# A change to a kernel

A Trainium2 kernel in Tile. Each change is traced through the code before it is run; then its result is given, and at the end why.

## The inputs

From the reference program:

~~~python
kernel_name = 'mk_sandwich_d1_jaxref_r4_d6f964'
~~~

The reference program's inputs, by name, type and shape:

~~~text
L0_attn_x: float32 [4, 1024, 256]
L0_attn_ln1_g: float32 [256]
L0_attn_ln1_b: float32 [256]
L0_attn_wq: float32 [256, 256]
L0_attn_wk: float32 [256, 256]
L0_attn_wv: float32 [256, 256]
L0_attn_wo: float32 [256, 256]
L0_attn_bo: float32 [256]
L0_attn_ln2_g: float32 [256]
L0_attn_ln2_b: float32 [256]
L0_attn_w_ff1: float32 [256, 1024]
L0_attn_b_ff1: float32 [1024]
L0_attn_w_ff2: float32 [1024, 256]
L0_attn_b_ff2: float32 [256]
L0_attn_w_d: float32 [256, 256]
L0_attn_b_d: float32 [256]
L0_ffn_norm_w: float32 [256]
L0_ffn_w1: float32 [1024, 256]
L0_ffn_w3: float32 [1024, 256]
L0_ffn_w2: float32 [256, 1024]
L0_ffn_gate_w: float32 [8, 256]
L0_ffn_a1: float32 [8, 16, 256]
L0_ffn_b1: float32 [8, 1024, 16]
L0_ffn_a3: float32 [8, 16, 256]
L0_ffn_b3: float32 [8, 1024, 16]
L0_ffn_a2: float32 [8, 16, 1024]
L0_ffn_b2: float32 [8, 256, 16]
~~~

## The kernel

This version passes the check below. Parts that the changes do not touch are left out, as marked.

~~~python
from contextlib import ExitStack
import concourse.bass as bass
import concourse.tile as tile
from concourse import mybir
from concourse.masks import make_identity, make_upper_triangular
from concourse._compat import with_exitstack
F32 = mybir.dt.float32
U32 = mybir.dt.uint32
I32 = mybir.dt.int32
AF = mybir.ActivationFunctionType
ALU = mybir.AluOpType
AX = mybir.AxisListType
P = 128
D = 256
DC = D // P
HEADS, DH = 4, 64
FF = 1024
FC = FF // P
E, R = 8, 16
SCALING = 2.0
QK_SCALE = DH ** -0.25
NB, NTOK = 4, 1024
TB = 4
HT = TB // 2
BLK = TB * P
BPB = NTOK // BLK
NBLK = NB * BPB
HALF = P // 2
QUOTA = (4 * BLK, BLK, BLK)
REST = sum(QUOTA)
ROWS = REST + NBLK * BLK - min(QUOTA) + P
RW = 262
R_LO, R_HI, R_W, R_ID, R_SC, R_SH = range(D, D + 6)
ORDER = (
# ... lines 35 to 38 left out
V_LN1G, V_LN1B, V_LN2G, V_LN2B, V_BFF2, V_NORM, V_BFF1 = 0, 2, 4, 6, 8, 10, 12
# ... lines 40 to 63 left out
):
    nc = tc.nc
    PSUM = bass.MemoryType.PSUM
    wp = ctx.enter_context(tc.tile_pool(name="wp", bufs=1))
    sm = ctx.enter_context(tc.tile_pool(name="sm", bufs=2))
    xp = ctx.enter_context(tc.tile_pool(name="xp", bufs=3))
    sp = ctx.enter_context(tc.tile_pool(name="sp", bufs=2))
    bp = ctx.enter_context(tc.tile_pool(name="bp", bufs=1))
    x1p = ctx.enter_context(tc.tile_pool(name="x1p", bufs=2))
    gp = ctx.enter_context(tc.tile_pool(name="gp", bufs=4))
    qp = ctx.enter_context(tc.tile_pool(name="qp", bufs=2))
    mp1 = ctx.enter_context(tc.tile_pool(name="mp1", bufs=1))
    mp2 = ctx.enter_context(tc.tile_pool(name="mp2", bufs=2))
    ps = ctx.enter_context(tc.tile_pool(name="ps", bufs=2, space=PSUM))
    phh = ctx.enter_context(tc.tile_pool(name="phh", bufs=2, space=PSUM))
    pyy = ctx.enter_context(tc.tile_pool(name="pyy", bufs=1, space=PSUM))
    dr = ctx.enter_context(tc.tile_pool(name="dr", bufs=1, space=bass.MemoryType.DRAM))
    rows = dr.tile([ROWS, RW], F32, tag="rows", name="rows")
    kept = dr.tile([NBLK * BLK, RW], F32, tag="kept", name="kept")
    ident = wp.tile([P, P], F32, tag="ident", name="ident")
    make_identity(nc, ident)
    ones = wp.tile([P, P], F32, tag="ones", name="ones")
    nc.gpsimd.memset(ones, 1.0)
    neghalf = wp.tile([P, 2 * TB], F32, tag="neghalf", name="neghalf")
    nc.gpsimd.memset(neghalf, -0.5)
    eidx = wp.tile([P, E, R], F32, tag="eidx", name="eidx")
# ... lines 90 to 92 left out
    eidx_b = eidx_f.unsqueeze(1).to_broadcast([P, TB, P])
    eidx_h = eidx_f.rearrange("p (h r) -> p h r", h=2)
    before = wp.tile([P, P], F32, tag="before", name="before")
    make_upper_triangular(nc, before, 1.0, diag=False)
    quota = wp.tile([P, 3, HT], F32, tag="quota", name="quota")
    second = wp.tile([P, 3, HT], F32, tag="second", name="second")
    origin = wp.tile([P, 3, HT], F32, tag="origin", name="origin")
# ... lines 100 to 103 left out
    full = wp.tile([P, 2 * BPB, 3], F32, tag="full", name="full")
    wants = sorted({(after, n) for _, _, after, n in ORDER if any(n)})
    for k, (_, n) in enumerate(wants):
        for c in range(3):
            nc.gpsimd.memset(full[:, k, c : c + 1], float(n[c]))
    count = wp.tile([P, 3], F32, tag="count", name="count")
    short = wp.tile([P, 3], F32, tag="short", name="short")
    nc.gpsimd.memset(count, 0.0)
    nc.gpsimd.memset(short, 0.0)
    number = wp.tile([P, TB], F32, tag="number", name="number")
    nc.gpsimd.iota(number, pattern=[[1, TB]], base=0, channel_multiplier=TB,
                   allow_small_or_imprecise_dtypes=True)
    flank = wp.tile([P, 2], F32, tag="flank", name="flank")
    nc.gpsimd.memset(flank[0:HALF, 0:1], -1.0)
    nc.gpsimd.memset(flank[0:HALF, 1:2], 1.0)
    nc.gpsimd.memset(flank[HALF:P, 0:1], 1.0)
    nc.gpsimd.memset(flank[HALF:P, 1:2], 0.0)
    cbds = []
    for c in range(DC):
        t = wp.tile([P, P], F32, tag=f"cbd{c}", name=f"cbd{c}")
        nc.gpsimd.memset(t, 0.0)
        cbds.append(t)
    xts = {}
    def tokens(ap, i):
        return ap[i * BLK : (i + 1) * BLK, :].rearrange("(p t) d -> p t d", t=TB)
    def load_x(i):
        xt = xp.tile([P, TB, RW], F32, tag="x", name=f"x_{i}")
        nc.sync.dma_start(out=xt[:, :, 0:D], in_=tokens(x, i))
        xts[i] = xt
    def load_w(eng, src, shape, name, pattern=None, **kw):
        t = wp.tile(shape, F32, tag=name, name=name)
        eng.dma_start(out=t, in_=src.rearrange(pattern, **kw) if pattern else src)
        return t
# ... lines 137 to 143 left out
    wff2_s = mp1.tile([P, FC, D], F32, tag="actA", name="wff2_s")
# ... lines 145 to 153 left out
    b3_s = load_w(nc.sync, b3, [P, FF], "b3_s")
    a2_s = load_w(nc.sync, a2, [P, FC, P], "a2_s", "(c p) f -> p c f", p=P)
    w2_s = load_w(nc.sync, w2, [P, FC, D], "w2_s", "(c p) f -> p c f", p=P)
    b2_s = load_w(nc.sync, b2, [P, D], "b2_s")
    none = mp1.tile([P, BLK], F32, tag="kz", name="none")
    nc.gpsimd.memset(none, float(NBLK * BLK))
    nc.sync.dma_start(
        out=rows[0 : NBLK * BLK, :].rearrange("(p n) d -> p n d", p=P),
        in_=none[:, 0:RW].unsqueeze(1).to_broadcast([P, NBLK * TB, RW]),
    )
    free = {"V": 0.0, "A": 0.0, "G": 0.0}
    pe, idle = [0.0], [0.0]
    homes = [(ps, "ps"), (ps, "ps"), (phh, "ph"), (phh, "ph"), (pyy, "py")]
    slots, last = [0.0] * len(homes), [0]
    def now():
        return pe[0] / 2400.0 + idle[0]
    def plan(engine, cost, after):
        free[engine] = max(free[engine], now(), after) + cost
        return free[engine] + 0.1
    def V(cost, after=0.0):
        return plan("V", cost, after)
    def A(cost, after=0.0):
        return plan("A", cost, after)
    def G(cost, after=0.0):
        return plan("G", cost, after)
    def calm():
        return free["V"] - 0.5
    def psum(name):
        last[0] = slots.index(min(slots))
        slots[last[0]] = 1e9
        pool, tag = homes[last[0]]
        if tag == "ps":
            return ps.tile([P, BLK], F32, tag=tag, name=name)
        return pool.tile([P, 2, BLK], F32, tag=tag, name=name)[:, 0, :]
    def read_out(end, slot=None):
        slots[last[0] if slot is None else slot] = end
        return end
    def blk(shape, tag, name):
        return bp.tile(shape, F32, tag=tag, name=name)
    def small(shape, tag, name, bufs=None):
        return sm.tile(shape, F32, tag=tag, name=name, **({"bufs": bufs} if bufs else {}))
    def mm(out_, lhsT, rhs, start, stop, **kw):
        pe[0] += 4 * max(rhs.shape[-1], 64) * min(lhsT.shape[0], lhsT.shape[-1], P) // P
        nc.tensor.matmul(out_, lhsT=lhsT, rhs=rhs, start=start, stop=stop, **kw)
    def flip(out_, in_):
        pe[0] += 2 * P
        nc.tensor.transpose(out_, in_, ident)
    def vcol(v, c):
        return vec[:, v + c : v + c + 1]
    def tiles(name, n=TB):
        return (small([P, n, 6], "st", f"st_{name}", 8),
                small([P, n, 2], f"mv{name[:2]}", f"mv_{name}", 6))
    def stats(t, st, mv, js, after=0.0, o=0):
        for j in js:
            nc.vector.bn_stats(out=st[:, j - o, :], in_=t[:, j, 0:D])
            nc.vector.bn_aggr(out=mv[:, j - o, :], in_=st[:, j - o, :])
            end = V(0.57, after)
        return end
    def rsqrt(mv, eps, name, after=0.0):
        n = mv.shape[1]
        a = small([P, n], "rsa", f"rsa_{name}", 8)
        r = small([P, n], "rs", f"rs_{name}", 8)
        nc.vector.tensor_scalar(a, mv[:, :, 1], eps, None, ALU.add)
        nc.gpsimd.tensor_tensor(r, a, neghalf[:, 0:n], ALU.pow)
        return a, r, G(1.1, V(0.15, after))
    def rsqrt2(mv, eps, eps2, name, tag, after=0.0):
        n = mv.shape[1]
        a = small([P, 2, n], "r2a", f"r2a_{name}", 6)
        q = small([P, n], "r2q", f"r2q_{name}", 6)
        r = small([P, 2, n], tag, f"r2_{name}", 6)
        nc.vector.tensor_scalar(a[:, 0, :], mv[:, :, 1], eps, None, ALU.add)
        nc.vector.reciprocal(q, a[:, 0, :])
        nc.vector.tensor_tensor(q, q, mv[:, :, 1], ALU.mult)
        nc.vector.tensor_scalar(a[:, 1, :], q, eps2, None, ALU.add)
        nc.gpsimd.tensor_tensor(
            r.rearrange("p a t -> p (a t)"), a.rearrange("p a t -> p (a t)"),
            neghalf[:, 0 : 2 * n], ALU.pow,
        )
        return r, G(1.1 if n < TB else 1.65, V(0.6, after))
    def less_mean(mv, r, name):
        m = small([P, mv.shape[1]], "lm", f"lm_{name}", 8)
        nc.vector.scalar_tensor_tensor(m, mv[:, :, 0], -1.0, r, ALU.mult, ALU.mult)
        return m, V(0.15)
    def normalize(dst, src, mv, r, lm, lm_end, who, o=0):
        ends = []
        for k, w in enumerate(who):
            j = o + k
            if w == "V":
# ... lines 242 to 253 left out
    def transposed(src, name, evacuate):
        for c in range(DC):
            pt = psum(f"pt_{name}_{c}")
            for j in range(TB):
                flip(pt[:, j * P : (j + 1) * P], src[:, j, c * P : (c + 1) * P])
            evacuate(c, pt)
            end = read_out(A(0.7, now() + 0.2))
            yield end if c == DC - 1 else 0.0
    wff2d_s = wp.tile([P, FC, D], F32, tag="wff2d", name="wff2d")
    bff1_s = wp.tile([P, FC], F32, tag="bff1", name="bff1")
    cs_s = wp.tile([P, D], F32, tag="cs", name="cs")
# ... lines 265 to 285 left out
    def prepare_ff():
# ... lines 287 to 289 left out
        wff2T = mp1.tile([P, DC, FF], F32, tag="actB", name="wff2T")
# ... lines 291 to 335 left out
    def front(i):
        b, h = divmod(i, BPB)
        def new(what, shape):
            pool, tag = {
                "z": (x1p, "x1"), "hT": (bp, "h2T"), "q": (mp1, "copy"), "k0": (gp, "g"),
                "k1": (gp, "g"),
            }[what] if i == 1 else (bp, what)
            return pool.tile(shape, F32, tag=tag, name=f"{what}_{i}")
# ... lines 344 to 359 left out
        hT = new("hT", [P, DC, BLK])
        def to_h(c, pt):
            nc.scalar.activation(
                hT[:, c, :], pt, AF.Identity, bias=vcol(V_LN1B, c), scale=vcol(V_LN1G, c)
            )
        yield from transposed(z, f"h{i}", to_h)
        q = new("q", [P, TB, D])
        for jj in range(0, TB, 2):
# ... lines 368 to 434 left out
        qT = qp.tile([P, DC, BLK], F32, tag="qT", name=f"qT_{i}")
        qTs[i] = qT
        def to_q(c, pt):
            nc.scalar.copy(qT[:, c, :], pt)
        for _ in transposed(q, f"q{i}", to_q):
            yield 0.0
        kt = new("q", [P, TB, D])
        for jj in range(0, TB, 2):
# ... lines 443 to 456 left out
        if h == 0:
            kz = mp1.tile([P, DC, D], F32, tag="kz", name=f"kz_{b}")
# ... lines 459 to 471 left out
        zk = mix = mp1.tile([P, DC, D], F32, tag="mix", name=f"mix_{b}")
        pt = psum(f"pzk_{b}")
# ... lines 474 to 502 left out
    def middle(i):
        xt, qT, mix = xts[i], qTs[i], mixes[i // BPB]
        mv, r = norms[i]
        x1 = x1p.tile([P, TB, D], F32, tag="x1", name=f"x1_{i}")
# ... lines 507 to 509 left out
        for jj in range(0, TB, 2):
# ... lines 511 to 531 left out
        h2T = blk([P, DC, BLK], "h2T", f"h2T_{i}")
        def to_h2(c, pt):
            nc.scalar.copy(h2T[:, c, :], pt)
        yield from transposed(x1, f"h2_{i}", to_h2)
        yield lambda: i > 0 or once.done
        y = x1
        W = BLK // 2
        for hf in range(2):
            ts = slice(hf * W, (hf + 1) * W)
            gs = []
            for fp in range(FC // 2):
                pf = psum(f"pf_{i}_{hf}_{fp}")
                g = gp.tile([P, BLK], F32, tag="g", name=f"g_{i}_{hf}_{fp}")
# ... lines 545 to 590 left out
    def tail(i, hf, y, mv, e):
# ... lines 592 to 594 left out
        _, r, e = rsqrt(mv, 1e-5, f"y_{u}", e)
# ... lines 596 to 610 left out
        W = BLK // 2
        gT = mp1.tile([P, DC, W], F32, tag="gT", name=f"gT_{u}")
        pt = psum(f"pt_t{u}")
# ... lines 614 to 631 left out
        at = sm.tile([P, HT, 8], U32, tag="at", name=f"at_{u}")
# ... lines 633 to 638 left out
        nc.scalar.activation(th, th, AF.Tanh, scale=0.5)
# ... lines 640 to 645 left out
        kind = small([P, 3, HT], "kind", f"kind_{u}")
# ... lines 647 to 671 left out
        V(0.4)
        row = small([P, 3, HT], "row", f"row_{u}")
        nc.vector.tensor_tensor(row, rank, second, ALU.is_ge)
        nc.vector.scalar_tensor_tensor(row, row, 256.0, rank, ALU.mult, ALU.add)
        nc.vector.tensor_tensor(row, row, origin, ALU.add)
        over = small([P, 3, HT], "over", f"over_{u}")
        past = small([P, 3, HT], "past", f"past_{u}")
        nc.vector.tensor_tensor(over, rank, quota, ALU.is_ge)
        nc.vector.tensor_tensor(past, rank, quota, ALU.subtract)
        nc.vector.tensor_scalar(past, past, 0.0, None, ALU.max)
        rest = small([P, HT], "rest", f"rest_{u}")
        nc.vector.tensor_reduce(rest, past.rearrange("p c t -> p t c"), AX.X, ALU.add)
        nc.vector.tensor_scalar(rest, rest, float(REST), None, ALU.add)
        nc.vector.tensor_tensor(past, rest.unsqueeze(1).to_broadcast([P, 3, HT]), row, ALU.subtract)
        nc.vector.tensor_tensor(past, past, over, ALU.mult)
        nc.vector.tensor_tensor(row, row, past, ALU.add)
        nc.vector.tensor_tensor(row, row, kind, ALU.mult)
        nc.vector.tensor_reduce(rest, row.rearrange("p c t -> p t c"), AX.X, ALU.add)
        to = sm.tile([P, HT], I32, tag="to", name=f"to_{u}")
        nc.vector.tensor_copy(to, rest)
        e = V(1.6)
        for j in range(HT):
            scatter(rows, to[:, j : j + 1], xt[:, o + j, :], ROWS - 1, "rows")
        nc.sync.dma_start(out=tokens(kept, i)[:, ts, :], in_=xt[:, ts, :])
        stored[i] = stored.get(i, 0) + 1
        if stored[i] == 2:
            routed[i] = G(2.2, e) + 3.0
            for k, (after, _) in enumerate(wants):
                if after == i:
                    lack = small([P, 3], "lack", f"lack_{i}")
                    nc.vector.tensor_tensor(lack, count, full[:, k, :], ALU.is_lt)
                    nc.vector.tensor_tensor(short, short, lack, ALU.max)
                    V(0.15)
        else:
            G(2.2, e)
    def normed(dst, row, end, js=range(TB)):
        ends = []
        for j in js:
            sc, sh = row[:, j, R_SC : R_SC + 1], row[:, j, R_SH : R_SH + 1]
            if j % 2 == 0:
                nc.vector.tensor_scalar(dst[:, j, :], row[:, j, 0:D], sc, sh, ALU.mult, ALU.add)
                ends.append(V(0.41, end))
            else:
                nc.scalar.activation(dst[:, j, :], row[:, j, 0:D], AF.Identity, bias=sh, scale=sc)
                ends.append(A(0.6, end))
        return max(ends)
    def scatter(dst, at, src, last_row, group):
        ins = nc.gpsimd.indirect_dma_start(
            out=dst[:, :], out_offset=bass.IndirectOffsetOnAxis(ap=at, axis=0), in_=src,
            in_offset=None, bounds_check=last_row, oob_is_err=False,
        ).ins
        if group in groups:
            tc.declare_no_dep(ins, group=group, reason="no two of these rows are the same")
        groups.add(group)
        tc.add_to_no_dep_group(group, ins)
    groups = set()
    moe, taken, ended = {}, set(), set()
    def prepare(n, kind, src):
        row = sp.tile([P, TB, RW], F32, tag="row", name=f"row_{n}")
        nc.sync.dma_start(out=row, in_=src)
        yield now() + 3.0
        u0 = mp2.tile([P, 2, BLK], F32, tag="u0", name=f"u0_{n}")
        t = u0.rearrange("p a n -> p (a n)").rearrange("p (t d) -> p t d", d=D)
        e = normed(t, row, 0.0)
        to = sm.tile([P, TB], I32, tag="back", name=f"back_{n}")
        nc.vector.tensor_scalar(to, row[:, :, R_ID], 0.0, float(NBLK * BLK), ALU.max, ALU.min)
        V(0.15)
        yield e
        tT = mp2.tile([P, DC, BLK], F32, tag="tT", name=f"tT_{n}")
        def to_t(c, pt):
            nc.scalar.activation(tT[:, c, :], pt, AF.Copy, scale=vcol(V_NORM, c))
        yield from transposed(t, f"s{n}", to_t)
        yield calm()
        m0 = mp2.tile([P, BLK], F32, tag="m0", name=f"m0_{n}")
        m1 = mp2.tile([P, BLK], F32, tag="m1", name=f"m1_{n}")
        wt = mp2.tile([P, BLK], F32, tag="wt", name=f"wt_{n}")
        sel = m1.rearrange("p (t r) -> p t r", r=P)
        if kind == "LU":
            for j in range(TB):
                nc.vector.tensor_tensor(
                    sel[:, j, :].rearrange("p (h r) -> p h r", h=2), eidx_h,
                    row[:, j, R_LO : R_HI + 1].unsqueeze(2).to_broadcast([P, 2, HALF]),
                    ALU.is_equal,
                )
                e = V(0.24)
        elif kind == "H":
            for k in range(2):
                for j in range(2):
                    nc.vector.tensor_tensor(
                        sel[:, 2 * k + j, :].rearrange("p (h r) -> p h r", h=2), eidx_h,
                        row[:, j : TB : 2, R_LO + k : R_LO + k + 1].to_broadcast([P, 2, HALF]),
                        ALU.is_equal,
                    )
                    e = V(0.24)
        else:
            nc.vector.tensor_tensor(
                sel, eidx_b, row[:, :, R_LO : R_LO + 1].to_broadcast([P, TB, P]), ALU.is_equal
            )
            e = V(0.69)
        yield e
        pm = psum(f"pm_{n}")
        for j in range(TB):
            flip(pm[:, j * P : (j + 1) * P], sel[:, j, :])
        nc.scalar.activation(m0, pm, AF.Copy, scale=SCALING)
        e = read_out(A(0.6, now() + 0.2))
        yield 0.0
        if kind == "G":
            nc.vector.tensor_tensor(
                sel, eidx_b, row[:, :, R_HI : R_HI + 1].to_broadcast([P, TB, P]), ALU.is_equal
            )
            yield V(0.69)
            pm = psum(f"pm1_{n}")
            for j in range(TB):
                flip(pm[:, j * P : (j + 1) * P], sel[:, j, :])
            nc.scalar.activation(m1, pm, AF.Copy, scale=SCALING)
            e = read_out(A(0.6, now() + 0.2))
            yield 0.0
        def weights():
            pm = psum(f"pmw_{n}")
            for j in range(TB):
                flip(pm[:, j * P : (j + 1) * P], row[:, j, R_W : R_W + 1].to_broadcast([P, P]))
            nc.scalar.copy(wt, pm)
            if kind == "LU":
                nc.scalar.activation(m1, pm, AF.Identity, bias=flank[:, 1:2], scale=flank[:, 0:1])
                A(0.6, now() + 0.2)
            elif kind == "H":
                nc.scalar.copy(m1[0:HALF, 0 : BLK // 2], pm[0:HALF, 0 : BLK // 2])
                nc.scalar.copy(m1[HALF:P, 0 : BLK // 2], pm[HALF:P, BLK // 2 : BLK])
                A(0.8, now() + 0.2)
            return read_out(A(0.6, now() + 0.2))
        us = [u0]
        if kind == "LU":
            w = weights()
            yield max(e, calm())
            nc.gpsimd.tensor_tensor(m1, m1, m0, ALU.mult)
            G(1.3, w)
            for a in range(2):
                pu = psum(f"pu_{n}_{a}")
                for c in range(DC):
                    mm(pu, a13_s[:, c, a * P : (a + 1) * P], tT[:, c, :], c == 0, c == DC - 1)
                nc.vector.tensor_tensor(u0[:, a, :], pu, m0, ALU.mult)
                e = read_out(V(0.69, now() + 0.2))
                yield 0.0
        elif kind == "H":
            yield max(e, calm())
            dm = wt
            nc.vector.tensor_tensor(
                dm[:, 0 : BLK // 2], m0[:, BLK // 2 : BLK], m0[:, 0 : BLK // 2], ALU.subtract
            )
            V(0.4)
            pu = psum(f"pu_{n}")
            for a in range(2):
                for c in range(DC):
                    for h in range(2):
                        r = slice(h * HALF, (h + 1) * HALF)
                        mm(pu[r, a * 256 : (a + 1) * 256],
                           a13_s[:, c, a * P + h * HALF : a * P + (h + 1) * HALF],
                           tT[:, c, h * 256 : (h + 1) * 256], a == 0 and c == 0,
                           a == 1 and c == DC - 1, skip_group_check=True)
            for k, m in enumerate((m0, dm)):
                nc.vector.tensor_tensor(
                    u0[:, k, :].rearrange("p (a n) -> p a n", a=2),
                    pu.rearrange("p (a n) -> p a n", a=2),
                    m[:, 0 : BLK // 2].unsqueeze(1).to_broadcast([P, 2, BLK // 2]), ALU.mult,
                )
                e = V(0.69, now() + 0.2)
            read_out(e)
        else:
            yield max(e, calm())
            dm = wt
            nc.vector.tensor_tensor(dm, m1, m0, ALU.subtract)
            V(0.69)
            us.append(mp1.tile([P, 2, BLK], F32, tag="copy", name=f"u1_{n}"))
            for a in range(2):
                pu = psum(f"pu_{n}_{a}")
                for c in range(DC):
                    mm(pu, a13_s[:, c, a * P : (a + 1) * P], tT[:, c, :], c == 0, c == DC - 1)
                nc.vector.tensor_tensor(us[a][:, 0, :], pu, m0, ALU.mult)
                nc.vector.tensor_tensor(us[a][:, 1, :], pu, dm, ALU.mult)
                e = read_out(V(1.38, now() + 0.2))
                yield 0.0
        if kind != "LU":
            weights()
        moe[n] = (row, to, tT, m0, m1, wt, us, e)
    W13 = ((w1_s, b1_s), (w3_s, b3_s))
    def experts(n, kind):
        row, to, tT, m0, m1, wt, us, ready = moe[n]
        halves = [mp1.tile([P, FC // 2, BLK], F32, tag=t, name=f"{t}_{n}") for t in ("actA", "actB")]
        low, high = slice(0, HALF), slice(HALF, P)
        HB = BLK // 2
        py = pyy.tile([P, 2, BLK], F32, tag="py", name=f"py_{n}")
        def new(tag, name):
            return mp2.tile([P, BLK], F32, tag=tag, name=f"{name}_{n}")
        def two(ap):
            return ap.rearrange("p (h n) -> p h n", h=2)
        def base(f):
            ph = phh.tile([P, 2, BLK], F32, tag="ph", name=f"ph_{n}_{f}")
            fs = slice(f * P, (f + 1) * P)
            for a, (w, _) in enumerate(W13):
                for c in range(DC):
                    if kind == "H":
                        for h in range(2):
                            mm(ph[:, h, a * HB : (a + 1) * HB], w[:, c, fs],
                               tT[:, c, h * HB : (h + 1) * HB], a == 0 and c == 0, False,
                               skip_group_check=True)
                    else:
                        mm(ph[:, a, :], w[:, c, fs], tT[:, c, :], c == 0,
                           kind == "LU" and c == DC - 1)
            return ph
        def swiglu(h1, h3, th, after):
            nc.scalar.activation(th, h1, AF.Tanh, scale=0.5)
            e = A(0.6, after)
            nc.vector.scalar_tensor_tensor(th, th, 1.0, h1, ALU.add, ALU.mult)
            nc.vector.tensor_tensor(th, th, h3, ALU.mult)
            return V(1.38, e)
        def inner(f, k, ph):
            fs = slice(f * P, (f + 1) * P)
            act = new(f"act{k}", f"act{k}_{f}")
            if kind == "G":
                for a, (_, bw) in enumerate(W13):
                    mm(ph[:, a, :], bw[:, fs], us[a][:, k, :], False, True,
                       **({"skip_group_check": True} if k else {}))
                return act, swiglu(ph[:, 0, :], ph[:, 1, :], act, now() + 0.2)
            for a, (_, bw) in enumerate(W13):
                for h, r in enumerate((low, high)):
                    mm(ph[:, h, a * HB : (a + 1) * HB], bw[r, fs],
                       us[0][r, k, a * HB : (a + 1) * HB], False, a == 1, skip_group_check=True)
            return act, swiglu(ph[:, :, 0:HB], ph[:, :, HB:BLK], two(act), now() + 0.2)
        def down(f, acts):
            if kind == "G":
                for k in range(2):
                    mm(py[:, k, :], a2_s[:, f, :], acts[k], f == 0, f == FC - 1)
                return
            for k in range(2):
                for h, r in enumerate((low, high)):
                    mm(py[r, 0, k * HB : (k + 1) * HB], a2_s[:, f, r],
                       acts[k][:, h * HB : (h + 1) * HB], f == 0 and k == 0,
                       f == FC - 1 and k == 1, skip_group_check=True)
        def mixed(f, acts, e):
            ac = halves[f // 4][:, f % 4, :]
            nc.gpsimd.tensor_tensor(ac, acts[1], acts[0], ALU.subtract)
            nc.gpsimd.tensor_tensor(ac, ac, wt, ALU.mult)
            nc.gpsimd.tensor_tensor(ac, ac, acts[0], ALU.add)
            G(3.8, e)
        def halved(f, ph, bc):
            fs = slice(f * P, (f + 1) * P)
            for a, (_, bw) in enumerate(W13):
                mm(ph[:, a, :], bw[low, fs], us[0][low, a, :], False, True, skip_group_check=True)
                mm(py[:, a, :], bw[high, fs], us[0][high, a, :], True, True)
            at = now() + 0.2
            acts = [new(f"act{k}", f"act{k}_{f}") for k in range(2)]
            nc.scalar.activation(acts[0], ph[:, 0, :], AF.Tanh, scale=0.5)
            e0 = A(0.6, at)
            nc.vector.tensor_tensor(py, py, bc, ALU.add)
            e1 = V(1.22, at)
            nc.scalar.activation(acts[1], py[:, 0, :], AF.Tanh, scale=0.5)
            e1 = A(0.6, e1)
            for h, act, e in ((ph, acts[0], e0), (py, acts[1], e1)):
                nc.vector.scalar_tensor_tensor(act, act, 1.0, h[:, 0, :], ALU.add, ALU.mult)
                nc.vector.tensor_tensor(act, act, h[:, 1, :], ALU.mult)
                e = V(1.38, e)
            return acts, e
        def copied(f, ph):
            bc = mp1.tile([P, 2, BLK], F32, tag="copy", name=f"copy_{n}_{f}")
            for a in range(2):
                nc.scalar.copy(bc[:, a, :], ph[:, a, :])
                e = A(0.6, now() + 0.2 - 1.7 * (1 - a))
            return bc, e
        def down_lu(f, acts):
            pa = psum(f"pya_{n}_{f}")
            for k, r in enumerate((low, high)):
                mm(pa[r, :], a2_s[:, f, r], acts[k], True, True)
            if f == 0:
                nc.vector.tensor_copy(yacc, pa)
            else:
                nc.vector.tensor_tensor(yacc, yacc, pa, ALU.add)
            return read_out(V(0.69, now() + 0.2))
        ph = base(0)
        if kind == "LU":
            yacc = mp1.tile([P, BLK], F32, tag="yacc", name=f"yacc_{n}")
            bc, e = copied(0, ph)
            yield max(ready, e)
            for f in range(FC):
                acts, ea = halved(f, ph, bc)
                if f:
                    down_lu(f - 1, pend)
                mixed(f, acts, ea)
                pend = acts
                if f < FC - 1:
                    yield 0.0
                    ph = base(f + 1)
                    bc, e = copied(f + 1, ph)
                    yield max(e, ea)
            e = ea
        else:
            yield ready
            pend = None
            for f in range(FC):
                a0, e = inner(f, 0, ph)
                nxt = base(f + 1) if f < FC - 1 else None
                yield e
                a1, e = inner(f, 1, ph)
# ... lines 974 to 977 left out
                yield 0.0
        o = tT.rearrange("p c n -> p (c n)").rearrange("p (t d) -> p t d", d=D)
        po = phh.tile([P, 2, BLK], F32, tag="ph", name=f"po_{n}")
        def share(j):
            return po[:, j // 2, j % 2 * D : (j % 2 + 1) * D]
        def up(j, f):
            mm(share(j), halves[f // 4][:, f % 4, j * P : (j + 1) * P], w2_s[:, f, :],
               j % 2 == 0 and f == 0, False, skip_group_check=True)
        def finish(jj):
            for j in (jj, jj + 1):
                if kind == "H":
                    r = high if jj else low
                    mm(share(j), ym[r, (j - jj) * P : (j - jj + 1) * P], b2_s[r, :], False,
                       j % 2 == 1, skip_group_check=True)
                else:
                    mm(share(j), ym[:, j * P : (j + 1) * P], b2_s, False, j % 2 == 1,
                       skip_group_check=True)
            nc.scalar.activation(
                o[:, jj : jj + 2, :].rearrange("p t d -> p (t d)"), po[:, jj // 2, :], AF.Copy,
                scale=0.5,
            )
            A(0.6, now() + 0.2)
        def end(jj, m):
# ... lines 1001 to 1004 left out
            for j in range(m):
                nc.vector.bn_stats(out=st[:, j, :], in_=o[:, jj + j, :])
                nc.vector.bn_aggr(out=mv[:, j, :], in_=st[:, j, :])
                V(0.57, free["A"])
                if j == 1 and m == TB:
                    yield calm()
            nc.vector.tensor_scalar(a[:, 0:m], mv[:, 0:m, 1], 1e-5, None, ALU.add)
            nc.gpsimd.tensor_tensor(r[:, 0:m], a[:, 0:m], neghalf[:, 0:m], ALU.pow)
            yield G(1.0, V(0.15))
            lm = small([P, TB], "lm", f"lm_o_{n}_{jj}", 8)
# ... lines 1015 to 1018 left out
            for j in range(m):
                if m == TB or j % 2:
                    nc.scalar.activation(
                        o[:, jj + j, :], o[:, jj + j, :], AF.Identity, bias=lm[:, j : j + 1],
                        scale=r[:, j : j + 1],
                    )
                    ee = A(0.4, e)
                else:
                    nc.vector.tensor_scalar(
                        o[:, jj + j, :], o[:, jj + j, :], r[:, j : j + 1], lm[:, j : j + 1],
                        ALU.mult, ALU.add,
                    )
                    ee = V(0.41, e)
            yield ee
            if m == TB:
                nc.gpsimd.tensor_tensor(o, o, row[:, :, 0:D], ALU.add)
                G(2.4)
            else:
                nc.vector.tensor_tensor(
                    o[:, jj : jj + m, :], o[:, jj : jj + m, :], row[:, jj : jj + m, 0:D], ALU.add
                )
                V(0.65)
            for j in range(jj, jj + m):
                scatter(out, to[:, j : j + 1], o[:, j, :], NBLK * BLK - 1, "out")
                G(1.1)
            if jj + m == TB:
                ended.add(n)
            yield 0.0
        for j in range(2):
            for f in range(FC - 1):
                up(j, f)
            yield 0.0
        yield e
        ym = new("act0", "ym")
        if kind == "LU":
            e = down_lu(FC - 1, pend)
            nc.vector.tensor_tensor(ym, yacc, m1, ALU.mult)
            e = V(0.69)
        else:
            down(FC - 1, pend)
            y1 = new("act1", "ym1")
            if kind == "H":
                m, w, w0 = HB, m1[:, 0:HB], m0[:, 0:HB]
                w1_, p0, p1 = m0[:, HB:BLK], py[:, 0, 0:HB], py[:, 0, HB:BLK]
            else:
                m, w, w0, w1_, p0, p1 = BLK, wt, m0, m1, py[:, 0, :], py[:, 1, :]
            y0, y1 = ym[:, 0:m], y1[:, 0:m]
            nc.vector.tensor_tensor(y0, p0, w0, ALU.mult)
            nc.vector.tensor_tensor(y1, p1, w1_, ALU.mult)
            nc.vector.tensor_tensor(y1, y1, y0, ALU.subtract)
            nc.vector.tensor_tensor(y1, y1, w, ALU.mult)
            nc.vector.tensor_tensor(y0, y0, y1, ALU.add)
            e = V(3.5 * m / BLK, now() + 0.2)
        for j in range(2):
            up(j, FC - 1)
        for f in range(FC):
            up(2, f)
        yield e
        finish(0)
        final = n == len(ORDER) - 1
        if final:
            closing.append(Stream(always, lambda: end(0, 2)))
        for f in range(FC):
            up(3, f)
        finish(2)
        closing.append(Stream(always, lambda: end(2, 2) if final else end(0, TB)))
    closing = []
    class Stream:
        def __init__(self, may, *gs):
            self.steps = (h for g in gs for h in g())
            self.may = may
            self.ready, self.done = 0.0, False
        def can(self):
            if self.done or not self.may() or min(slots) > now() + 0.2:
                return False
            self.may = always
            return self.ready <= now()
        def step(self):
            h = next(self.steps, None)
            if h is None:
                self.done = True
            elif callable(h):
                self.may = h
            else:
                self.ready = h
    def always():
        return True
    EN = mybir.EngineType
    with tc.manual_schedule(engines={EN.PE, EN.DVE, EN.Activation, EN.Pool}):
        fronts = [
            Stream(lambda i=i: i < 3 or stored.get(i - 3) == 2,
                   *([prepare_attn] if i == 0 else []), lambda i=i: front(i))
            for i in range(NBLK)
        ]
        once = Stream(always, prepare_ff)
        blocks = [
            Stream(lambda i=i: i // BPB in mixes and (i < 2 or 2 * i - 3 in turned),
                   lambda i=i: middle(i))
            for i in range(NBLK)
        ]
        ready = [
            Stream(lambda n=n, after=after: after in routed and now() >= routed[after]
                   and (n == 0 or n - 1 in moe) and (n < 2 or n - 2 in ended),
                   lambda n=n, kind=kind, at=at: prepare(
                       n, kind,
                       rows[at : at + BLK, :].rearrange("(t p) d -> p t d", p=P)))
            for n, (kind, at, after, _) in enumerate(ORDER)
        ]
        def sides():
            yield from closing
            yield from ready
            yield from tails
            for i in range(NBLK):
                yield blocks[i]
                yield fronts[i]
            yield once
        def side():
            return next((s for s in sides() if s.can()), None)
        def wait(main=None):
            at = [s.ready for s in [*sides(), *([main] if main else [])] if not s.done]
            at += [min(slots) - 0.2, *routed.values()]
            idle[0] += max(min((t for t in at if t > now()), default=now()) - now(), 0.05)
        for n, (kind, _, after, _) in enumerate(ORDER):
            while not ready[n].done:
                s = side()
                if s:
                    s.step()
                else:
                    wait()
            del homes[2:], slots[2:]
            main = Stream(always, lambda: experts(n, kind))
            while not main.done:
                s = side()
                if s:
                    s.step()
                elif main.ready <= now():
                    main.step()
                else:
                    wait(main)
        for s in closing:
            while not s.done:
                s.step()
    flag = sm.tile([P, 1], F32, tag="flag", name="flag")
    nc.vector.tensor_reduce(flag, short, AX.X, ALU.max)
    flag_i = sm.tile([P, 1], I32, tag="flag_i", name="flag_i")
    nc.vector.tensor_copy(flag_i, flag)
    lacking = nc.values_load(flag_i[0:1, 0:1], min_val=0, max_val=1)
    with tc.If(lacking > 0):
        with tc.For_i(0, NBLK, 1) as i:
            groups.clear()
            closing.clear()
            for _ in prepare("all", "G", kept[bass.ds(i * BLK, BLK), :].rearrange(
                    "(t p) d -> p t d", p=P)):
                pass
            for _ in experts("all", "G"):
                pass
            for s in closing:
                while not s.done:
                    s.step()
_VECS = ["attn_ln1_g", "attn_ln1_b", "attn_ln2_g", "attn_ln2_b", "attn_b_ff2", "ffn_norm_w", "attn_b_ff1"]
def kernel(**inputs):
    import numpy as _np
    import concourse.bacc as _bacc
    import concourse.tile as _tile
    from concourse import mybir as _mybir
    from concourse.bass_utils import run_bass_kernel_spmd as _run
    g = {n[3:]: _np.asarray(v) for n, v in inputs.items()}
    shape = g["attn_x"].shape
    laid = {
        "x": g["attn_x"].reshape(NB * NTOK, D),
        "vecs": _np.concatenate([g[n].reshape(-1, P).T for n in _VECS], axis=1),
        "wqv": _np.concatenate([g["attn_wq"], g["attn_wv"]], axis=1),
        "wk": g["attn_wk"],
        "wo": g["attn_wo"],
        "bo": g["attn_bo"],
        "wff1": g["attn_w_ff1"],
        "wff2": g["attn_w_ff2"],
        "wd": g["attn_w_d"],
        "bd": g["attn_b_d"],
        "a13": _np.concatenate([g["ffn_a1"].reshape(E * R, D), g["ffn_a3"].reshape(E * R, D)], axis=0).T,
        "gate": g["ffn_gate_w"].T,
        "w1": g["ffn_w1"].T,
        "w3": g["ffn_w3"].T,
        "b1": g["ffn_b1"].transpose(0, 2, 1).reshape(E * R, FF),
        "b3": g["ffn_b3"].transpose(0, 2, 1).reshape(E * R, FF),
        "a2": g["ffn_a2"].reshape(E * R, FF).T,
        "w2": g["ffn_w2"].T,
        "b2": g["ffn_b2"].transpose(0, 2, 1).reshape(E * R, D),
    }
    nc = _bacc.Bacc("TRN2", target_bir_lowering=False, num_devices=1)
    arrays, args = {}, []
    for name, a in laid.items():
        a = _np.ascontiguousarray(a)
        arrays[f"in_{name}_dram"] = a
        args.append(nc.dram_tensor(f"in_{name}_dram", a.shape, _mybir.dt.from_np(a.dtype), kind="ExternalInput").ap())
    args.append(nc.dram_tensor("out_0_dram", (NB * NTOK, D), F32, kind="ExternalOutput").ap())
    with _tile.TileContext(nc) as tc:
        sandwich_kernel(tc, *args)
    r = _run(nc, [arrays], core_ids=[0])
    return r.results[0]["out_0_dram"].reshape(shape)
~~~

## The check

Each version is built for the chip and then run in the instruction-level simulator with its race detector on. The run must end, and the outputs must be finite and agree with the reference within bounds. A version can fail by a data race, a semaphore race, a deadlock, NaN or inf, wrong values, a read of memory that it has not written, or a refusal by the build. The simulator fills memory that was never written with NaN and refuses most reads of bytes that still belong to an earlier tile. Tile gives a tile its slot at its first write; tiles of one tag take their slots in the order in which the code first writes them, while other ready work may be reordered; a deadlock over slots is found when the kernel is built.

## Change 1, to the kernel above

~~~diff
--- before.py
+++ after.py
@@ -176,6 +176,18 @@
         return plan("A", cost, after)
     def G(cost, after=0.0):
         return plan("G", cost, after)
+    later = []
+    def defer(key, after, cost, do):
+        later.append((key, after, cost, do))
+    def catch_up(key=None, soon=None):
+        while later:
+            if soon is not None and max(free["G"], later[0][1]) > soon:
+                break
+            if key is not None and key not in [k for k, *_ in later]:
+                break
+            _, after, cost, do = later.pop(0)
+            do()
+            G(cost, after)
     def calm():
         return free["V"] - 0.5
     def psum(name):
@@ -730,18 +742,6 @@
         row = sp.tile([P, TB, RW], F32, tag="row", name=f"row_{n}")
         nc.sync.dma_start(out=row, in_=src)
         yield now() + 3.0
-        u0 = mp2.tile([P, 2, BLK], F32, tag="u0", name=f"u0_{n}")
-        t = u0.rearrange("p a n -> p (a n)").rearrange("p (t d) -> p t d", d=D)
-        e = normed(t, row, 0.0)
-        to = sm.tile([P, TB], I32, tag="back", name=f"back_{n}")
-        nc.vector.tensor_scalar(to, row[:, :, R_ID], 0.0, float(NBLK * BLK), ALU.max, ALU.min)
-        V(0.15)
-        yield e
-        tT = mp2.tile([P, DC, BLK], F32, tag="tT", name=f"tT_{n}")
-        def to_t(c, pt):
-            nc.scalar.activation(tT[:, c, :], pt, AF.Copy, scale=vcol(V_NORM, c))
-        yield from transposed(t, f"s{n}", to_t)
-        yield calm()
         m0 = mp2.tile([P, BLK], F32, tag="m0", name=f"m0_{n}")
         m1 = mp2.tile([P, BLK], F32, tag="m1", name=f"m1_{n}")
         wt = mp2.tile([P, BLK], F32, tag="wt", name=f"wt_{n}")
@@ -768,6 +768,12 @@
                 sel, eidx_b, row[:, :, R_LO : R_LO + 1].to_broadcast([P, TB, P]), ALU.is_equal
             )
             e = V(0.69)
+        u0 = mp2.tile([P, 2, BLK], F32, tag="u0", name=f"u0_{n}")
+        t = u0.rearrange("p a n -> p (a n)").rearrange("p (t d) -> p t d", d=D)
+        te = normed(t, row, 0.0)
+        to = sm.tile([P, TB], I32, tag="back", name=f"back_{n}")
+        nc.vector.tensor_scalar(to, row[:, :, R_ID], 0.0, float(NBLK * BLK), ALU.max, ALU.min)
+        V(0.15)
         yield e
         pm = psum(f"pm_{n}")
         for j in range(TB):
@@ -775,17 +781,6 @@
         nc.scalar.activation(m0, pm, AF.Copy, scale=SCALING)
         e = read_out(A(0.6, now() + 0.2))
         yield 0.0
-        if kind == "G":
-            nc.vector.tensor_tensor(
-                sel, eidx_b, row[:, :, R_HI : R_HI + 1].to_broadcast([P, TB, P]), ALU.is_equal
-            )
-            yield V(0.69)
-            pm = psum(f"pm1_{n}")
-            for j in range(TB):
-                flip(pm[:, j * P : (j + 1) * P], sel[:, j, :])
-            nc.scalar.activation(m1, pm, AF.Copy, scale=SCALING)
-            e = read_out(A(0.6, now() + 0.2))
-            yield 0.0
         def weights():
             pm = psum(f"pmw_{n}")
             for j in range(TB):
@@ -799,12 +794,28 @@
                 nc.scalar.copy(m1[HALF:P, 0 : BLK // 2], pm[HALF:P, BLK // 2 : BLK])
                 A(0.8, now() + 0.2)
             return read_out(A(0.6, now() + 0.2))
+        if kind == "LU":
+            w = weights()
+            defer(("m1", n), w, 1.3, lambda: nc.gpsimd.tensor_tensor(m1, m1, m0, ALU.mult))
+            yield 0.0
+        if kind == "G":
+            nc.vector.tensor_tensor(
+                sel, eidx_b, row[:, :, R_HI : R_HI + 1].to_broadcast([P, TB, P]), ALU.is_equal
+            )
+            yield V(0.69)
+            pm = psum(f"pm1_{n}")
+            for j in range(TB):
+                flip(pm[:, j * P : (j + 1) * P], sel[:, j, :])
+            nc.scalar.activation(m1, pm, AF.Copy, scale=SCALING)
+            e = read_out(A(0.6, now() + 0.2))
+            yield 0.0
+        yield te
+        tT = mp2.tile([P, DC, BLK], F32, tag="tT", name=f"tT_{n}")
+        def to_t(c, pt):
+            nc.scalar.activation(tT[:, c, :], pt, AF.Copy, scale=vcol(V_NORM, c))
+        yield from transposed(t, f"s{n}", to_t)
         us = [u0]
         if kind == "LU":
-            w = weights()
-            yield max(e, calm())
-            nc.gpsimd.tensor_tensor(m1, m1, m0, ALU.mult)
-            G(1.3, w)
             for a in range(2):
                 pu = psum(f"pu_{n}_{a}")
                 for c in range(DC):
@@ -813,7 +824,6 @@
                 e = read_out(V(0.69, now() + 0.2))
                 yield 0.0
         elif kind == "H":
-            yield max(e, calm())
             dm = wt
             nc.vector.tensor_tensor(
                 dm[:, 0 : BLK // 2], m0[:, BLK // 2 : BLK], m0[:, 0 : BLK // 2], ALU.subtract
@@ -837,7 +847,6 @@
                 e = V(0.69, now() + 0.2)
             read_out(e)
         else:
-            yield max(e, calm())
             dm = wt
             nc.vector.tensor_tensor(dm, m1, m0, ALU.subtract)
             V(0.69)
@@ -886,6 +895,7 @@
             return V(1.38, e)
         def inner(f, k, ph):
             fs = slice(f * P, (f + 1) * P)
+            catch_up((n, f - 2, 2))
             act = new(f"act{k}", f"act{k}_{f}")
             if kind == "G":
                 for a, (_, bw) in enumerate(W13):
@@ -909,16 +919,18 @@
                        f == FC - 1 and k == 1, skip_group_check=True)
         def mixed(f, acts, e):
             ac = halves[f // 4][:, f % 4, :]
-            nc.gpsimd.tensor_tensor(ac, acts[1], acts[0], ALU.subtract)
-            nc.gpsimd.tensor_tensor(ac, ac, wt, ALU.mult)
-            nc.gpsimd.tensor_tensor(ac, ac, acts[0], ALU.add)
-            G(3.8, e)
+            for k, (x0, x1, op) in enumerate((
+                (acts[1], acts[0], ALU.subtract), (ac, wt, ALU.mult), (ac, acts[0], ALU.add)
+            )):
+                defer((n, f, k), e, 1.28,
+                      lambda x0=x0, x1=x1, op=op: nc.gpsimd.tensor_tensor(ac, x0, x1, op))
         def halved(f, ph, bc):
             fs = slice(f * P, (f + 1) * P)
             for a, (_, bw) in enumerate(W13):
                 mm(ph[:, a, :], bw[low, fs], us[0][low, a, :], False, True, skip_group_check=True)
                 mm(py[:, a, :], bw[high, fs], us[0][high, a, :], True, True)
             at = now() + 0.2
+            catch_up((n, f - 2, 2))
             acts = [new(f"act{k}", f"act{k}_{f}") for k in range(2)]
             nc.scalar.activation(acts[0], ph[:, 0, :], AF.Tanh, scale=0.5)
             e0 = A(0.6, at)
@@ -1030,25 +1042,26 @@
                     )
                     ee = V(0.41, e)
             yield ee
-            if m == TB:
-                nc.gpsimd.tensor_tensor(o, o, row[:, :, 0:D], ALU.add)
-                G(2.4)
-            else:
+            if m < TB:
                 nc.vector.tensor_tensor(
                     o[:, jj : jj + m, :], o[:, jj : jj + m, :], row[:, jj : jj + m, 0:D], ALU.add
                 )
-                V(0.65)
+                ee = V(0.65)
+            def store(j):
+                if m == TB:
+                    nc.gpsimd.tensor_tensor(o[:, j, :], o[:, j, :], row[:, j, 0:D], ALU.add)
+                scatter(out, to[:, j : j + 1], o[:, j, :], NBLK * BLK - 1, "out")
+                if j == TB - 1:
+                    ended.add(n)
             for j in range(jj, jj + m):
-                scatter(out, to[:, j : j + 1], o[:, j, :], NBLK * BLK - 1, "out")
-                G(1.1)
-            if jj + m == TB:
-                ended.add(n)
+                defer(("out", n, j), ee, 1.75 if m == TB else 1.1, lambda j=j: store(j))
             yield 0.0
         for j in range(2):
             for f in range(FC - 1):
                 up(j, f)
             yield 0.0
         yield e
+        catch_up((n, FC - 2, 2))
         ym = new("act0", "ym")
         if kind == "LU":
             e = down_lu(FC - 1, pend)
@@ -1069,11 +1082,12 @@
             nc.vector.tensor_tensor(y1, y1, w, ALU.mult)
             nc.vector.tensor_tensor(y0, y0, y1, ALU.add)
             e = V(3.5 * m / BLK, now() + 0.2)
-        for j in range(2):
+        for f in range(FC - 1):
+            up(2, f)
+        catch_up((n, FC - 1, 2))
+        yield max(e, free["G"])
+        for j in range(3):
             up(j, FC - 1)
-        for f in range(FC):
-            up(2, f)
-        yield e
         finish(0)
         final = n == len(ORDER) - 1
         if final:
@@ -1133,10 +1147,12 @@
                 yield fronts[i]
             yield once
         def side():
+            catch_up(soon=now() + 0.2)
             return next((s for s in sides() if s.can()), None)
         def wait(main=None):
             at = [s.ready for s in [*sides(), *([main] if main else [])] if not s.done]
             at += [min(slots) - 0.2, *routed.values()]
+            at += [max(free["G"], later[0][1])] if later else []
             idle[0] += max(min((t for t in at if t > now()), default=now()) - now(), 0.05)
         for n, (kind, _, after, _) in enumerate(ORDER):
             while not ready[n].done:
@@ -1158,6 +1174,7 @@
         for s in closing:
             while not s.done:
                 s.step()
+        catch_up()
     flag = sm.tile([P, 1], F32, tag="flag", name="flag")
     nc.vector.tensor_reduce(flag, short, AX.X, ALU.max)
     flag_i = sm.tile([P, 1], I32, tag="flag_i", name="flag_i")
@@ -1175,6 +1192,7 @@
             for s in closing:
                 while not s.done:
                     s.step()
+            catch_up()
 _VECS = ["attn_ln1_g", "attn_ln1_b", "attn_ln2_g", "attn_ln2_b", "attn_b_ff2", "ffn_norm_w", "attn_b_ff1"]
 def kernel(**inputs):
     import numpy as _np
~~~

### Trace

1. Hunks in order.
- `defer`/`catch_up`: a Python FIFO `later` of GpSimd work, traced late.
- `prepare`: `normed`, `to` move after `sel`; `tT` moves after the masks (tags u0, tT, m0, m1, wt in `mp2`, back in `sm`; both bufs 2).
- G second mask moves below `weights`; LU `weights()` runs early; `m1*m0` deferred as ("m1", n).
- Three `yield max(e, calm())` removed.
- `inner`, `halved`: `catch_up((n, f-2, 2))` before allocating act0/act1.
- `mixed`: three GpSimd writes of `halves[f//4][:, f%4, :]` deferred.
- `end`: residual add per j, scatter and `ended.add(n)` deferred.
- `experts` tail: two `catch_up` calls; `up` reordered on `po`.
- `side`, `wait`, two final `catch_up()`.

2. Mechanism. Tile takes dependencies from the order in which accesses are traced, so a deferred write must be traced before its readers. `catch_up(key)` pops from the front until `key` is gone, so all older entries are traced too. `catch_up(soon=...)` stops when `max(free["G"], later[0][1]) > soon`, so it guarantees nothing.

3. `prepare` order. `sel` is a view of `m1`. LU: `sel` written, flipped into `pm`, `m0` written, then `weights()` overwrites `m1`; the flips are traced earlier, so the overwrite waits for them. G: second `sel`, flips, `m1 = 2*pm`, then `dm = m1 - m0`. H: `dm = wt` is read by the `u0` products before the closing `weights()` rewrites `wt`. `u0` is written as `t` by `normed`, read by `transposed`, then overwritten. Every new position follows its writer. Each removed yield only set a Python time, and no semaphore goes with it.

4. Deferred `m1*m0`. Reader: `ym = yacc*m1` in `experts(n)`. ("m1", n) is queued during `prepare(n)`, ahead of every (n, f, k). `halved(2)` calls `catch_up((n, 0, 2))`, which either finds the key and pops through it, or finds it already popped, and FIFO order then popped ("m1", n) earlier. `m0` is not rewritten for LU. Closed by the FIFO.

5. act slots, LU, FC = 8, bufs 2. f=0: acts in slot A, mix 0 queued. f=1: slot B, key (n,-1,2) is absent so nothing pops. f=2 reuses A after `catch_up((n,0,2))` traces its readers; `down_lu(0)` came at f=1. f=7 reuses B after (n,5,2). `ym` (act0) reuses the f=6 slot after `catch_up((n, 6, 2))`; `down_lu(6)` was traced at f=7. `y1` (act1) likewise. For G and H, `mixed` is called in lines 974 to 977, which are left out.

6. `po` flags. New order: bank 0 gets j=0 f0..6 (start at f0), j=1 f0..6; bank 1 gets j=2 f0..6 (start at f0); then `up(0..2, 7)`, `finish(0)`, j=3 f0..7, `finish(2)`. The Trainium skill, "PSUM — Partial Sum Buffer", states that a starting matmul clears the written-bits of its own bank only, and that later matmuls overwrite where bits are clear. One start per bank, issued first; j=1 and j=3 use disjoint columns. Sums are intact. `catch_up((n, 7, 2))` precedes `up(j, 7)`.

7. Does every `up` read follow the mix that writes it? The printed tail begins:
`for j in range(2): for f in range(FC - 1): up(j, f)`, then `yield 0.0`, and only later `catch_up((n, FC - 2, 2))`. `up(0, 6)` reads `halves[1][:, 2, 0:128]`, written only by (n, 6, 0..2). The last keyed flush before it is in `halved(7)` for LU, in `inner(7, 1)` for G and H: `catch_up((n, 5, 2))`. So f=6 rests on `side()` alone.

8. LU by hand. Trip f=6: `halved(6)` returns `ea`, the end of the last vector op plus 0.1; `mixed(6)` queues three entries with `after = ea`. `yield 0.0`: `side()` runs, but `now()` is well short of `ea`, since about 4 time units of vector work were just planned. Then `base(7)`, `copied`, `yield max(e, ea)`. The main loop steps `main` once `main.ready <= now()`; `side()` runs first each turn with `soon = now() + 0.2`. Entry (n,6,0) pops once `now() + 0.2 >= max(free["G"], ea)`. `G(1.28, ea)` then sets `free["G"]` to at least `ea + 1.28`, and the loop breaks. So at `now()` near `ea` one entry of three is out.

9. `main` steps: `halved(7)` (flush of f=5, already older), `down_lu(6)`, `mixed(7)` queued. With f = 7 the `if f < FC - 1` branch is skipped, so there is no yield; control runs straight into `up(0, 0..6)`. No `side()` lies between. (n,6,1) and (n,6,2) are out only if `main` was held until about `ea + 2.4`. It can be held by `e` from `copied(7)` (about 0.9 after `base(7)`, which costs 4×2048/2400 = 3.4) or by side streams. `ea` lies about 0.2+0.69+1.22+1.38+1.38 = 4.9 after `halved(6)` with a backlog from `down_lu`, while `down_lu` plus `base(7)` plus `e` give about 0.9+3.4+0.9 = 5.2. The two are close; `main` resumes well before `ea + 2.4` unless side steps fill the gap. `wait(main)` advances only to the nearest event, and `main.ready` is among them. When the GpSimd backlog is larger, even (n,6,0) is still queued.

10. What `up(0, 6)` then reads. Case a: (n,6,0) traced, the rest not. It reads `acts[1] - acts[0]`, written under this tile's name, finite; the later writes wait behind the matmul. Tokens of j=0 (and perhaps j=1) get a wrong f=6 term. Case b: nothing traced; the slice of tag actB still holds an earlier tile's bytes, which the simulator refuses. GpSimd load per trip is 3.84 against a trip of about 6, plus four deferred stores of 1.75 and the `rsqrt` and tail scatters, so a backlog is plausible early in a block; by f=6 the keyed flushes add cost in lumps: `catch_up((n,4,2))` in `halved(6)` adds up to 3.84 for mix 4, besides any older entries, while mix 5 normally drains through `side()` during trip 6. If mix 5 is late, it sits ahead of mix 6 and case b follows. The contents of `ORDER` are left out, so the count of LU blocks is not known. For G and H a `yield 0.0` ends trip 7 after `yield e`, giving mix 6 more turns, still unguaranteed.

11. Deferred stores. `store(j)` reads `o` (tT tile), `row`, `to`, all bufs 2. `prepare(n+2)` waits on `n - 2 in ended`, now set inside the last store, so slot reuse follows the readers. The final block uses `end(0,2)`, `end(2,2)`; FIFO keeps j order and the last `catch_up()` drains inside the schedule. In the `If` body `catch_up()` drains each trip; there is no `side()` there, so `up(0, 6)` is traced before mix 6 for certain, though that body runs only when `lacking > 0`. GpSimd operands `o[:, j, :]` and `row[:, j, 0:D]` are SBUF: legal.

12. Weighing. Steps 3 to 6 and 11 close on printed lines. The open fault is `up(0, 6)` traced ahead of `catch_up((n, FC - 2, 2))`. Case a gives wrong finite values at the end of the run; case b stops the simulator at the read, and it needs to occur in just one of the blocks to be met first. The timing of step 9 puts `main.ready` at or after `ea`, with `side()` called before the step, so the first entry pops whenever GpSimd is free; it takes a backlog to block it. Over several blocks, with side streams adding GpSimd cost, at least one backlog at f=6 is somewhat more likely than none, though not certain. Forecast: a refused read of another tile's bytes in `halves[1]`, with wrong values close behind.

Verdict before the run: it reads memory that it has not written, or goes out of bounds (chance of passing: 14 in 100).

### Result

The version read memory that it had not written, or went out of bounds.

~~~text
RuntimeError: Attempt to read data for sbuf tensor actB_0_1798 (id: 303) accessed memory that's potentially conflicting with
  - wff2T_232 (line 302, id: 51)
~~~

## Trying a fix

Steps 7 and 10, case b, found it: `actB_0_1798` is `halves[1]` of block 0, and `wff2T_232` is the earlier tile of tag actB. The flush for f=6 must precede the first `up(j, f)` loop; moving it there still serves `ym`.

~~~diff
--- before.py
+++ after.py
@@ -1057,4 +1057,5 @@
                 defer(("out", n, j), ee, 1.75 if m == TB else 1.1, lambda j=j: store(j))
             yield 0.0
+        catch_up((n, FC - 2, 2))
         for j in range(2):
             for f in range(FC - 1):
@@ -1062,5 +1063,4 @@
             yield 0.0
         yield e
-        catch_up((n, FC - 2, 2))
         ym = new("act0", "ym")
         if kind == "LU":
~~~

All three writes for f=6 are now traced before `up(0, 6)`, and the keyed flush before `up(0, FC - 1)` still covers f=7. The FIFO traces older entries first, and their operands already have traced writers, so no cyclic wait appears. No tile or byte is added. The remaining risk is a changed stream order that exposes a slot deadlock over tag copy, or something in the left-out lines 974 to 977. Chance of passing: 86 in 100.

The patched version passed the check.

The run confirms the cause and the moved flush. No chip ran the patched version. The patch cures the fault, since all three f=6 writes now precede `up(0, 6)` in the trace. The printed lines show this for LU. For G and H it also needs `mixed(6)` to be called before the moved flush, in lines 974 to 977, which are left out; there the pass is the only support. It also serves the `If` body, which runs the same `experts` lines. It gives up a little deferral: mix 6 and older entries no longer wait for `side()` turns. The other hunks were not tested alone.

## Why change 1 failed

Tile takes its dependencies from the order in which accesses are traced, so a writer traced after its reader is made to wait for that reader, and the reader does not wait for it. In the original kernel `mixed` issued its writes at once, on the printed LU path ahead of every `up`. A chip would be harmed too, as the code shows: the matmul would take stale bytes as `lhsT` and add their product with `w2_s[:, 6, :]` into `po` (not run).

The trace in hindsight. Step 7 decided it: "f=6 rests on `side()` alone". Step 5 is false in "`y1` (act1) likewise" if taken for LU: `y1` is allocated only in the `else` branch, for G and H. Step 9's figures are off. `down_lu(5)` is planned after `halved(6)`, so its 0.69 is not part of `ea`, which is 0.2+1.22+1.38+1.38+0.1 = 4.28 when VectorE has no other backlog. `plan` starts no earlier than `now()`, so `e` from `copied(7)` is 0.6+0.6+0.1 = 1.3 after `base(7)`, not 0.9, and the sum is about 5.6, not 5.2. With the 1.7 of the matmuls in `halved`, a trip is about 7.3, not step 10's 6. The result settles step 10's doubt: case b, and already in block 0, not over several blocks as step 12 reckoned. Steps 8 to 10 worked out LU timing; `ORDER` is left out, so the kind of block 0 is unknown. Step 11's `If`-body fault is the same one. Step 12 is false in "Steps 3 to 6 and 11 close on printed lines": step 5 leaves G and H to lines 974 to 977, and step 11 itself finds a fault in the `If` body. Step 3 is false in "Each removed yield only set a Python time": a yield in `prepare` also hands control back to the loop, which may then trace other streams and pop entries of `later`.

To carry over. When a change defers instruction emission into a queue, list every reader of each deferred write and check that on every path the write is traced before the reader, for example by a keyed or a full flush; a flush gated on estimated time alone does not guarantee this.
